# A change to a kernel

A Trainium2 kernel in raw Bass. Each change is traced through the code before it is run; then its result is given, and at the end why.

## The inputs

From the reference program:

~~~python
kernel_name = 'mk_xattn_ffn_d2_seqx_r4_82c9ed'
~~~

The reference program's inputs, by name, type and shape:

~~~text
x: float32 [16, 128, 512]
ctx_2048: float32 [16, 128, 512]
pos_BxS2: int32 [16, 128]
itok_BxS_4096_4607: int32 [16, 128]
L0_xattn_ln_w: float32 [512]
L0_xattn_ln_b: float32 [512]
L0_xattn_wq: float32 [2048, 512]
L0_xattn_wq_scale: float32 []
L0_xattn_q_in_scale: float32 [512]
L0_xattn_wqx: float32 [2048, 512]
L0_xattn_wqx_scale: float32 []
L0_xattn_qx_in_scale: float32 [512]
L0_xattn_wk: float32 [1024, 512]
L0_xattn_wk_scale: float32 []
L0_xattn_k_in_scale: float32 [512]
L0_xattn_wv: float32 [1024, 512]
L0_xattn_wv_scale: float32 []
L0_xattn_v_in_scale: float32 [512]
L0_xattn_w_kv_x: float32 [2048, 512]
L0_xattn_qln_w: float32 [128]
L0_xattn_qln_b: float32 [128]
L0_xattn_kln_w: float32 [128]
L0_xattn_kln_b: float32 [128]
L0_xattn_qxln_w: float32 [128]
L0_xattn_qxln_b: float32 [128]
L0_xattn_kxln_w: float32 [128]
L0_xattn_kxln_b: float32 [128]
L0_xattn_wproj: float32 [512, 4096]
L0_xattn_proj_w_scale: float32 []
L0_xattn_proj_in_scale: float32 []
L0_xattn_proj_smooth: float32 [4096]
L0_ffn_Wg: float32 [512, 8]
L0_ffn_w1: float32 [8, 512, 2048]
L0_ffn_w2: float32 [8, 2048, 512]
L1_xattn_Wq: float32 [2048, 512]
L1_xattn_Wk: float32 [512, 512]
L1_xattn_Wv: float32 [512, 512]
L1_xattn_Wo: float32 [512, 2048]
L1_xattn_q_norm_w: float32 [128]
L1_xattn_k_norm_w: float32 [128]
L1_ffn_router_w: float32 [8, 512]
L1_ffn_w1: float32 [8, 704, 512]
L1_ffn_w2: float32 [8, 512, 352]
~~~

## The kernel

This version passes the check below. Parts that the changes do not touch are left out, as marked.

~~~python
from contextlib import ExitStack
import numpy as np
import concourse.bass as bass
from concourse import mybir
ALU = mybir.AluOpType
ACT = mybir.ActivationFunctionType
AX_X = mybir.AxisListType.X
F32 = mybir.dt.float32
F16 = mybir.dt.float16
BF16 = mybir.dt.bfloat16
U16 = mybir.dt.uint16
U32 = mybir.dt.uint32
I32 = mybir.dt.int32
P = 128
B = 16
DM = 512
KT = DM // P
HD = 128
T = B * P
E = 8
RW = DM + 1 + E
FILL = E
PAD = E * T
# ... lines 24 to 26 left out
class Chain:
    def __init__(self, eng, sem):
        self.eng, self.sem, self.n = eng, sem, 0
    def add(self, ins):
        ins.then_inc(self.sem, 1)
        self.n += 1
# ... lines 33 to 43 left out
class Space:
    def __init__(self, nc, ctx, tag):
        self.nc, self.ctx, self.tag, self.sems = nc, ctx, tag, []
    def sb(self, name, shape, dt):
        return self.ctx.enter_context(self.nc.sbuf_tensor(f"{self.tag}_{name}", shape, dt))
    def ps(self, name, shape, dt=F32):
        return self.ctx.enter_context(self.nc.psum_tensor(f"{self.tag}_{name}", shape, dt))
    def sem(self, name):
        self.sems.append(self.ctx.enter_context(self.nc.semaphore(f"{self.tag}_{name}")))
        return self.sems[-1]
# ... lines 54 to 67 left out
CAP = 640
SLOTS = E * CAP
TILES = SLOTS // P
TRASH = SLOTS
# ... lines 72 to 79 left out
NORM_JOBS = [t for t, j in enumerate(JOBS) if "V" not in j]
V_JOBS = [t for t, j in enumerate(JOBS) if "V" in j]
# ... lines 82 to 84 left out
CAT_HEAD = [0, 4, 16, 20, 8, 12, 24, 28]
K_NAMES = ["K0", "K1", "KX0", "KX1"]
V_NAMES = ["V0", "V1", "VX0", "VX1"]
# ... lines 88 to 94 stand in the diff
def run_pipeline(eng, plan, jobs, score_at, chain=None, unroll=1, head=1):
    def do(stage, b, k, q):
        if not (isinstance(b, int) and b < 0):
            stage(b, k) if unroll == 1 else stage(b, k, q % 2)
    def slot(b, t, q, inputs=True):
        for kind, off, stage in plan:
            if kind == "in":
                if inputs and off == t and not (isinstance(b, int) and b == B - 1):
                    do(stage, b + 1, 0, q + 1)
                elif inputs and off == t + jobs and not (isinstance(b, int) and b == 0):
                    do(stage, b, 0, q)
                continue
            for late in range(4):
                u = t + late * jobs - off
                if kind == "job" and 0 <= u < jobs:
                    do(stage, b - late, u, q + late)
                elif kind != "job" and u in score_at:
                    a = score_at.index(u)
                    if kind == "att" or a == len(score_at) - 1:
                        do(stage, b - late, a, q + late)
    for t in range(2 * jobs):
        for kind, off, stage in plan:
            if kind == "in" and off == t:
                do(stage, 0, 0, 0)
    for b in range(unroll * head):
        for t in range(jobs):
            slot(b, t, b)
    if chain:
        chain.clear()
    with eng.Fori(head, B // unroll - 1) as i:
        for q in range(unroll):
            for t in range(jobs):
                slot(i * unroll + q, t, q)
        if chain:
            chain.clear()
    for b in range(B - unroll, B):
        for t in range(jobs):
            slot(b, t, b)
    for t in range(jobs, score_at[-1] + max(off for _, off, _ in plan) + 1):
        slot(B - 1, t, B - 1, inputs=False)
def layer0_attention(nc, I, x1_dram, disp, fill, spare, scattered):
    with ExitStack() as ctx:
# ... lines 137 to 142 left out
        ident = s.sb("ident", [P, P], F32)
# ... lines 144 to 146 left out
        wsc = s.sb("wsc", [P, 4, KT], F32)
        bsc = s.sb("bsc", [P, 4, KT], F32)
        isc = s.sb("isc", [P, 4, KT], F32)
# ... lines 150 to 154 left out
        xr, xrT = lent[:, 0:RW], lent[:, RW + 7:RW + 7 + DM]
# ... lines 156 to 159 left out
        trash = table[:, 3 * B * E:3 * B * E + 2 * B].rearrange("p (k b) -> p b k", b=B)
        rst = s.sb("rst", [P, 6], F32)
        rmv = s.sb("rmv", [P, 2], F32)
        rsl = s.sb("rsl", [P, 4], F32)
        rf = s.sb("rf", [P, 8, E], F32)
        rlg, rex, rtop, roh, rpos, rover, rhit, rlim = (rf[:, n, :] for n in range(8))
        rc = s.sb("rc", [P, 8], F32)
        rnb, rsum, rinv = (rc[:, n:n + 1] for n in range(3))
        rbest, rslot = rc[:, 4:6], rc[:, 6:8]
# ... lines 169 to 171 left out
        sidx = s.sb("sidx", [P, 2], U32)
# ... lines 173 to 185 left out
        xn = s.sb("xn", [P, DM], F32)
        y0 = s.sb("y0", [P, 4, KT, P], BF16)
# ... lines 188 to 208 left out
        SCB = s.ps("scb", [P, DM])
# ... lines 210 to 213 left out
        sem = {n: s.sem(n) for n in (
            "small", "ready", "wconv_act", "wconv_pool", "wconv_dve", "wx_hi", "gchain", "dchain", "achain",
            "x_in", "c_in", "x_stat", "x_scal", "x_norm", "x_tr", "x_t", "y_act", "y_pool", "xq", "xq_ok", "cx_hi", "cx_lo",
            "mm", "stat", "scal", "norm", "v_ok", "qtr", "q_ok",
            "score", "max", "exp", "rinv", "pnorm", "ptr", "p_ok", "pv", "oy", "cq", "proj",
            "xres", "x1", "out", "filled", "disp_filled", "rconst", "r_stat", "r_scal", "r_norm", "r_tr", "r_t",
# ... lines 220 to 231 left out
        before = [max((m for m in range(n) if buf[m] == x), default=None) for n, x in enumerate(buf)]
# ... lines 233 to 271 left out
        def _(sp):
            def x_load(b, k):
                if isinstance(b, int) and b == 0:
                    sp.dma_start(small[:], I["small"]).then_inc(sem["small"], 16)
                    sp.dma_start(ident[:], I["ident"]).then_inc(sem["small"], 16)
                    sp.dma_start(pair0[:], I["route_consts"][:, 3 * B * E:3 * B * E + 2]).then_inc(sem["small"], 16)
# ... lines 278 to 280 left out
                sp.dma_start(xt[:], I["x"][b, :, :]).then_inc(sem["x_in"], 16)
                sp.dma_start(cx[:], I["ctxT"][b, :, :].rearrange("(k p) t -> p k t", p=P)).then_inc(sem["c_in"], 16)
# ... lines 283 to 285 left out
            def weights(b, t):
# ... lines 287 to 292 left out
                if isinstance(b, int) and b == 0 and t == NJ:
# ... lines 294 to 298 left out
                    for n in range(4):
                        sp.dma_start(disp[n * TILES // 4 * P:(n + 1) * TILES // 4 * P, :].rearrange("(c p) d -> p c d", p=P),
                                     empty[:].unsqueeze(1).to_broadcast([P, TILES // 4, RW])).then_inc(sem["disp_filled"], 16)
            def residual(b, a):
                if a == 5:
                    sp.wait_ge(sem["x1"], b + 1)
                    sp.dma_start(xres[:], I["x"][b, :, :]).then_inc(sem["xres"], 16)
            def store(b, k):
                sp.wait_ge(sem["x1"], b + 2)
                sp.dma_start(x1_dram[b, :, :], x1b[:]).then_inc(sem["out"], 16)
                for dst in fill:
                    sp.dma_start(dst[bass.ds(b * FILL * P, FILL * P), :].rearrange("(c p) d -> p c d", c=FILL),
                                 empty[:].unsqueeze(1).to_broadcast([P, FILL, RW])).then_inc(sem["filled"], 16)
            run_pipeline(sp, [("job", 0, lambda b, t: weights(b, t + 1)), ("att", 5, residual), ("end", 10, store), ("in", 1, x_load)],
                         NJ, SCORE_AT, head=HEAD)
            sp.wait_ge(sem["out"], 16 * (B + 1))
            for dst in spare:
                sp.dma_start(dst, empty[:, 0:dst.shape[1]]).then_inc(sem["filled"], 16)
            sp.wait_ge(sem["filled"], 16 * (B * len(fill) + len(spare)))
        @block.tensor
        def _(pe):
            def x_transpose(b, k):
# ... lines 321 to 329 left out
            def project(b, t):
# ... lines 331 to 356 left out
                mm.then_inc(sem["mm"], 1)
            def q_transpose(b, t):
# ... lines 359 to 367 left out
            def scores(b, a):
# ... lines 369 to 377 left out
            def p_transpose(b, a):
# ... lines 379 to 387 left out
                if a in (0, NA - 1):
                    nxt = b + (2 if a == 0 else 3)
                    pe.wait_ge(sem["x_t"], min(nxt, B) if isinstance(b, int) else nxt)
# ... lines 391 to 393 left out
            def pv(b, a):
# ... lines 395 to 403 left out
                mm.then_inc(sem["pv"], 1)
            def out_project(b, a):
# ... lines 406 to 418 left out
            def r_transpose(b, k):
                pe.wait_ge(sem["p_ok"], kept(4, b + 1))
                if isinstance(b, int) and b == B - 1:
                    pe.wait_ge(sem["r_pos"], b)
                pe.wait_ge(sem["r_norm"], b + 1)
                for c in range(KT):
                    mm = pe.transpose(PTB[:, c * P:(c + 1) * P], xr[:, c * P:(c + 1) * P], ident[:])
                mm.then_inc(sem["r_tr"], 1)
            def r_logits(b, k):
# ... lines 428 to 432 left out
                mm.then_inc(sem["r_lgt"], 1)
            def r_prefix(b, k):
                pe.wait_ge(sem["p_ok"], kept(7, b + 1))
# ... lines 436 to 444 stand in the diff
            ch = Chain(dve, sem["dchain"])
            dve.sem_inc(sem["x1"], 1)
            dve.sem_inc(sem["out"], 16)
# ... lines 448 to 450 left out
            ch.add(dve.tensor_scalar(isc[:], cols[:, 2:6, :], 1.0 / QS, None, ALU.mult))
# ... lines 452 to 460 left out
            ch.link(dve.tensor_scalar(empty[:, DM:DM + 1], pair0[:, 0:1], -float(TRASH), 0.5, ALU.add, ALU.mult))
# ... lines 462 to 494 left out
                dve.wait_ge(sem["mm"], at(t, NJ, b))
# ... lines 496 to 513 left out
            def row_scale(b, a):
                dve.wait_ge(sem["exp"], at(a, NA, b))
                dve.reciprocal(ri[:, a % 2, :], rs[:, a % 2, :]).then_inc(sem["rinv"], 1)
            def o_quant(b, a):
                dve.wait_ge(sem["pv"], at(a, NA, b))
# ... lines 519 to 566 left out
            def r_slots(b, k):
# ... lines 568 to 576 left out
                dve.tensor_tensor(sidx[:], rslot, trash[:, bass.ds(b, 1), :].rearrange("p o k -> p (o k)"), ALU.min)\
                   .then_inc(sem["r_slot"], 1)
            def x_quant_of(n):
                return lambda b, k: x_quant(b, n)
            run_pipeline(dve, [("att", 2, row_scale), ("att", 1, smax), ("att", 6, o_quant), ("end", 10, final), ("end", 10, r_stats),
                               *(("in", at_, x_quant_of(n)) for n, at_ in enumerate(X_QUANT_AT)), ("job", 0, stats),
                               ("job", 0, convert), ("in", 3, x_stats), ("end", 16, r_scores), ("end", 18, r_pick),
                               ("end", 20, r_slots)], NJ, SCORE_AT, ch, head=HEAD)
        @block.scalar
        def _(act):
            act.wait_ge(sem["ready"], 1)
            def x_norm(b, k):
# ... lines 589 to 591 left out
                act.activation(xn[:], xt[:], ACT.Identity, bias=xsc[:, 7:8], scale=xsc[:, 5:6])\
                   .then_inc(sem["x_norm"], 1)
            def x_back(b, k):
                act.wait_ge(sem["x_tr"], b + 1)
                act.activation(xn[:], PTB[:], ACT.Copy).then_inc(sem["x_t"], 1)
            def y_part(b, k):
                act.wait_ge(sem["x_t"], b + 1)
                if not (isinstance(b, int) and b == 0):
                    act.wait_ge(sem["xq_ok"], 4 * b)
# ... lines 601 to 607 stand in the diff
                if not (isinstance(b, int) and b == 0):
                    act.wait_ge(sem["mm"], at(JOBS.index("VX1"), NJ, b - 1))
                act.activation(cx_hi[:], cx[:], ACT.Copy).then_inc(sem["cx_hi"], 1)
            def v_keep(b, t):
                if t in v_no:
                    src = MMB[BANK[t]]
                    i = V_NAMES.index(JOBS[t])
                    act.wait_ge(sem["mm"], at(t, NJ, b))
                    if not (isinstance(b, int) and b == 0):
                        act.wait_ge(sem["pv"], at(2 * i + 1 if i == 0 else {1: 5, 2: 3, 3: 7}[i], NA, b - 1))
                    col = 3 if "X" in JOBS[t] else 4
                    act.activation(vt[:, i, :], src[:], ACT.Copy, scale=scal[:, col:col + 1])\
                       .then_inc(sem["v_ok"], 1)
            def normalise(b, t):
# ... lines 622 to 628 left out
                for i in range(4):
                    ins = act.activation(nrm[:, n % 2, i * P:(i + 1) * P], src[:, i * P:(i + 1) * P], ACT.Identity,
                                         bias=sc_t[:, n % 2, 3, i:i + 1], scale=sc_t[:, n % 2, 2, i:i + 1])
                ins.then_inc(sem["norm"], 1)
            def q_keep(b, t):
# ... lines 634 to 649 left out
                act.activation(out, QTB[:], ACT.Identity, bias=hw[:, w + 1:w + 2],
                               scale=hw[:, w:w + 1]).then_inc(sem["q_ok"], 1)
            def exps(b, a):
# ... lines 653 to 655 left out
                for i in range(4):
                    ins = act.activation(pr[:, a % 2, i * P:(i + 1) * P], SCB[:, i * P:(i + 1) * P], ACT.Exp,
                                         bias=nb[:, a % 2, i:i + 1], scale=1.0, accum_out=rs[:, a % 2, i:i + 1])
                ins.then_inc(sem["exp"], 1)
            def p_keep(b, a):
                act.wait_ge(sem["ptr"], at(a, NA, b))
                if not (isinstance(b, int) and b == 0 and a < 2):
                    act.wait_ge(sem["pv"], at(a - 2, NA, b))
                act.activation(pT[:, a % 2, :], PTB[:], ACT.Copy).then_inc(sem["p_ok"], 1)
# ... lines 665 to 671 left out
            def r_norm(b, k):
                act.wait_ge(sem["r_scal"], b + 1)
                if not (isinstance(b, int) and b == 0):
                    act.wait_ge(scattered, 32 * b)
                act.activation(xr[:, 0:DM], x1b[:], ACT.Identity, bias=rsl[:, 3:4], scale=rsl[:, 1:2])\
                   .then_inc(sem["r_norm"], 1)
            def r_keep(b, k):
                act.wait_ge(sem["r_tr"], b + 1)
                act.activation(xrT, PTB[:], ACT.Copy).then_inc(sem["r_t"], 1)
            def r_exp(b, k):
                act.wait_ge(sem["r_max"], b + 1)
                act.activation(rex, rlg, ACT.Exp, bias=rnb, scale=1.0, accum_out=rsum).then_inc(sem["r_exp"], 1)
# ... lines 684 to 691 left out
        def _(pool):
# ... lines 693 to 712 left out
            def y_part_of(n):
                def y_part(b, k):
                    pool.wait_ge(sem["x_t"], b + 1)
                    if not (isinstance(b, int) and b == 0):
# ... lines 717 to 728 stand in the diff
                    if not (isinstance(b, int) and b == 0 and n == 0):
                        pool.wait_ge(sem["xq_ok"], at(n - 1, 4, b))
                    ch.add(pool.tensor_tensor(xqs[:], xq[:, n, :, :], in_scale(n), ALU.mult))
                return x_scaled
            def x_high_of(n):
                def x_high(b, k):
                    if not (isinstance(b, int) and b == 0):
                        last_use = max(t for t, name in enumerate(JOBS) if name[:-1] == SETS[n])
                        pool.wait_ge(sem["mm"], at(last_use, NJ, b - 1))
# ... lines 738 to 758 left out
            def pnorm(b, a):
                pool.wait_ge(sem["rinv"], at(a, NA, b))
# ... lines 761 to 770 left out
            def r_scatter(b, k):
                pool.wait_ge(sem["r_slot"], b + 1)
                pool.wait_ge(sem["disp_filled"], 16 * 4)
                ch.link(pool.tensor_tensor(rsl[:, 0:1], mone[:, 0:1], mone[:, 0:1], ALU.mult))
                for n in range(2):
                    pool.indirect_dma_start(
                        out=disp, out_offset=bass.IndirectOffsetOnAxis(ap=sidx[:, n:n + 1], axis=0),
                        in_=xr, in_offset=None).then_inc(scattered, 16)
# ... lines 779 to 790 left out
            pool.wait_ge(scattered, 32 * B)
# ... lines 792 to 837 left out
def layer0_experts(nc, I, disp, x_dram, added, w, wo, sincos, w1_dram, w2_dram):
    with ExitStack() as ctx:
        s = Space(nc, ctx, "e0")
        ident = s.sb("ident", [P, P], F32)
# ... lines 842 to 867 left out
        Y = [s.ps(f"y{n}", [P, DM]) for n in range(TPE)]
# ... lines 869 to 994 left out
        def _(act):
# ... lines 996 to 1031 left out
            def unit_high(n):
                act.wait_ge(staged[n % 2], 16 * (n // 2 + 1))
                act.activation(target1(w, wo, UNITS1[n], 0), st3[:, n % 2, :, :], ACT.Copy, scale=WS).then_inc(u_hi, 1)
            def body(e, last):
# ... lines 1036 to 1038 left out
                for c in range(FC):
# ... lines 1040 to 1052 left out
                    if first(e) and c == FC - 2:
                        act.wait_ge(args, 1)
                        act.activation(sincos[:, 0, :, :], sincos[:, 0, :, :], ACT.Sin).then_inc(rope_ok, 1)
                        act.activation(sincos[:, 1, :, :], sincos[:, 1, :, :], ACT.Sin).then_inc(rope_ok, 1)
# ... lines 1057 to 1061 left out
                for i in range(3, TPE):
                    ins = act.activation(yb[:, i, :], Y[i][:], ACT.Copy, scale=g_now[:, i:i + 1])
                ins.then_inc(ya_ok, 1)
# ... lines 1065 to 1074 left out
        def _(dve):
# ... lines 1076 to 1146 left out
            def body(e, last):
                dve.wait_ge(ya_ok, e + 1)
                dve.wait_ge(yv_ok, e + 1)
                dve.tensor_copy(g_now[:], gate[:, bass.ds(e * TPE, TPE)]).then_inc(g_ok, 1)
# ... lines 1151 to 1167 left out
                for i in range(3):
                    ins = dve.tensor_scalar(yb[:, i, :], Y[i][:], g_now[:, i:i + 1], None, ALU.mult)
                ins.then_inc(yv_ok, 1)
# ... lines 1171 to 1180 left out
        def _(pool):
# ... lines 1182 to 1192 left out
            def add_rows(e):
# ... lines 1194 to 1196 left out
                for i in range(TPE):
                    pool.indirect_dma_start(
                        out=x_dram, out_offset=bass.IndirectOffsetOnAxis(ap=r_now[:, i:i + 1], axis=0),
                        in_=yb[:, i, :], in_offset=None, compute_op=ALU.add).then_inc(added, 16)
# ... lines 1201 to 1210 left out
            scale_tile = ws_tile[:, 0:1].unsqueeze(2).to_broadcast([P, 2, DM])
            ch.link(pool.memset(ws_tile[:], WS))
            convert2(0, 0)
            ch.clear()
            experts(pool, body)
# ... lines 1216 to 1222 stand in the diff
        H = HD // 2
        nw = s.sb("nw", [P, 4, HD], F32)
        half = s.sb("half", [P, 8], F32)
# ... lines 1226 to 1232 left out
        xn = s.sb("xn", [P, DM], F32)
# ... lines 1234 to 1247 left out
        pr = s.sb("pr", [P, 2, 4, KEYS], F32)
        pq = [s.sb(f"pq{n}", [P, 2, 2, 4, P], F16) for n in ("h", "l")]
        pT = [s.sb(f"p{n}", [P, 2, 2, DM], F16) for n in ("h", "l")]
# ... lines 1251 to 1257 stand in the diff
        table = s.sb("table", [P, 3 * B * E + 2 * B + TILES], F32)
        wg = s.sb("wg", [P, KT, E], F32)
        iota_e = table[:, 0:E]
        trash = table[:, 3 * B * E:3 * B * E + B]
        tile_no = table[:, 3 * B * E + 2 * B:3 * B * E + 2 * B + TILES]
        rst = s.sb("rst", [P, 6], F32)
        rmv = s.sb("rmv", [P, 2], F32)
        rsl = s.sb("rsl", [P, 4], F32)
        rf = s.sb("rf", [P, 5, E], F32)
        rlg, rex, rtop, roh, rhit = (rf[:, n, :] for n in range(5))
        rc = s.sb("rc", [P, 10], F32)
        rnb, rsum, rinv = (rc[:, n:n + 1] for n in range(3))
        rbest, rslot, rtwo = rc[:, 4:6], rc[:, 6:8], rc[:, 8:10]
# ... lines 1271 to 1277 stand in the diff
        MMB = [s.ps(f"mm{n}", [P, DM]) for n in range(MM_BANKS)]
        RB = s.ps("rb", [P, DM])
        SCB = s.ps("scb", [P, 4, KEYS])
        OVB = s.ps("ovb", [P, DM])
        PRB = s.ps("prb", [P, DM])
        sem = {n: s.sem(n) for n in (
            "small", "ready", "dchain", "gchain", "x_in", "c_in", "x_stat", "x_scal", "x_norm",
            "x_hi", "x_lo", "c_hi", "c_lo", "tabs", "mm", "stat", "scal", "rot", "rsum", "norm", "qhi", "qlo",
# ... lines 1286 to 1291 stand in the diff
        def at(k, per, b):
            return b * per + (k + 1)
        def is0(b, k=0, below=1):
            return isinstance(b, int) and b == 0 and k < below
# ... lines 1296 to 1300 left out
        def _(sp):
            def x_load(b, k, q):
                if is0(b):
                    sp.dma_start(nw[:], I["norm_w1"]).then_inc(sem["small"], 16)
# ... lines 1305 to 1307 left out
                sp.dma_start(xt[:], x2_dram[b, :, :]).then_inc(sem["x_in"], 16)
                sp.dma_start(cx[:], I["ctxT"][b, :, :].rearrange("(k p) t -> p k t", p=P)).then_inc(sem["c_in"], 16)
# ... lines 1310 to 1313 left out
            def residual(b, a, q):
                sp.wait_ge(sem["x3"], b + 1)
                sp.dma_start(xres[:], x2_dram[b, :, :]).then_inc(sem["xres"], 16)
            def store(b, k, q):
                sp.wait_ge(sem["x3"], b + 2)
                sp.dma_start(x3_dram[b, :, :], x3b[:]).then_inc(sem["out"], 16)
            def p_turn(b, a, q):
                for half, done in ((0, "phi"), (1, "plo")):
                    sp.wait_ge(sem[done], at(a, NA1, b))
                    if half == 0:
                        sp.wait_ge(sem["pv"], at(a - 2, NA1, b) + 2)
# ... lines 1325 to 1333 left out
                        sp.wait_ge(sem["mm"], at(NJ1 - 1, NJ1, b - 2))
# ... lines 1335 to 1353 left out
            sp.wait_ge(sem["out"], 16 * (B + 1))
        @block.tensor
        def _(pe):
            pe.sem_inc(sem["pv"], 2)
# ... lines 1358 to 1362 left out
            def project(b, t, q):
# ... lines 1364 to 1378 left out
                mm.then_inc(sem["mm"], 1)
            def scores(b, a, q):
# ... lines 1381 to 1390 left out
            def pv(b, a, q):
# ... lines 1392 to 1398 left out
                mm.then_inc(sem["pv"], 1)
            def out_project(b, a, q):
# ... lines 1401 to 1403 left out
                for i in range(4):
                    mm = products(PRB[:], [o[:, a % 2, i * P:(i + 1) * P] for o in oT],
                                  [x[:, 4 * a + i, :] for x in wo], a == 0 and i == 0, a == NA1 - 1 and i == 3)
                mm.then_inc(sem["proj"], 1)
            def r_transpose(b, k, q):
                if is0(b):
                    pe.wait_ge(sem["rconst"], 16 * 4)
                else:
# ... lines 1412 to 1418 stand in the diff
                for c in range(KT):
                    mm = pe.matmul(RB[:, 0:E], xrT[:, c * P:(c + 1) * P], wg[:, c, :], start=(c == 0), stop=(c == KT - 1))
                mm.then_inc(sem["r_lgt"], 1)
            def r_prefix(b, k, q):
                pe.wait_ge(sem["r_mask"], b + 1)
                if not is0(b):
                    pe.wait_ge(sem["r_sum"], b)
                pe.matmul(RB[:, 0:E], up16[:, 0, :], rm[:, 0, :], start=True, stop=False)
                pe.matmul(RB[:, 0:E], up16[:, 1, :], rm[:, 1, :], start=False, stop=True).then_inc(sem["r_px"], 1)
            run_pipeline(pe, [("job", 0, project), ("att", 0, scores),
                              ("att", 5, pv), ("att", 6, out_project), ("end", 11, r_transpose), ("end", 13, r_logits),
                              ("end", 15, r_prefix)], NJ1, SCORE1, None, 2, HEAD1)
            pe.wait_ge(sem["r_sum"], B)
            pe.wait_ge(sem["r_pos"], B)
            pe.matmul(RB[:, E:2 * E], up16[:, 1, :], rm[:, 1, :], start=True, stop=True).then_inc(sem["r_cnt"], 1)
        @block.vector
        def _(dve):
# ... lines 1436 to 1447 left out
            def x_low(b, k, q):
# ... lines 1449 to 1451 left out
                dve.tensor_tensor(xq[1][:], xn[:], xq[0][:], ALU.subtract).then_inc(sem["x_lo"], 1)
# ... lines 1453 to 1459 left out
            def stats(b, t, q):
# ... lines 1461 to 1463 left out
                dve.wait_ge(sem["mm"], at(t, NJ1, b))
                job, n = norm_no[t], norm_no[t] % 2
                if not is0(b, job, 2):
                    dve.wait_ge(sem["norm"], at(job - 2, NN1, b))
                dve.wait_ge(sem["tabs"], b + 1)
                for i in range(4):
                    ins = dve.bn_stats(st[:, n, i, :, :].rearrange("p o s -> p (o s)"), src[:, i * P:(i + 1) * P])
                    ch.add(ins) if i < 3 else ins.then_inc(sem["stat"], 1)
                tab = {0: 1, 1: 2}.get(job, 0)
                x4 = src[:].rearrange("p (h d) -> p h d", h=4)
# ... lines 1474 to 1476 left out
                dve.tensor_tensor(r2[:, n, :, :].rearrange("p h (a d) -> p h a d", a=2), swapped,
                                  tabs[:, q, tab, 1, :].rearrange("p (a d) -> p a d", a=2).unsqueeze(1)
                                  .to_broadcast([P, 4, 2, H]), ALU.mult).then_inc(sem["rot"], 1)
# ... lines 1480 to 1491 left out
            def row_scale(b, a, q):
# ... lines 1493 to 1496 left out
                dve.tensor_scalar(ri[:, a % 2, :], ri[:, a % 2, :], PS, None, ALU.mult).then_inc(sem["rinv"], 1)
            def p_low(b, a, q):
# ... lines 1499 to 1501 left out
                for i in range(4):
                    ins = dve.scalar_tensor_tensor(out=pq[1][:, a % 2, :, i, :],
# ... lines 1504 to 1506 left out
                    ch.add(ins) if i < 3 else ins.then_inc(sem["plo"], 1)
# ... lines 1508 to 1520 left out
            def r_stats(b, k, q):
                if is0(b):
# ... lines 1523 to 1527 left out
                ch.link(dve.bn_stats(rst[:], x3b[:]))
                dve.bn_aggr(rmv[:], rst[:]).then_inc(sem["r_stat"], 1)
            def r_scores(b, k, q):
                dve.wait_ge(sem["r_lgt"], b + 1)
                dve.tensor_copy(rlg, RB[:, 0:E]).then_inc(sem["r_lg"], 1)
                dve.wait_ge(sem["r_lg"], b + 1)
                ch.add(dve.tensor_reduce(rnb, rlg, AX_X, ALU.max, negate=True))
                ch.link(dve.max(rtop, rlg))
                dve.max_index(rix[:], rtop, rlg).then_inc(sem["r_top"], 1)
                dve.wait_ge(sem["r_top"], b + 1)
                ch.link(dve.tensor_copy(rbest, rix[:, 0:2]))
                ch.link(dve.tensor_scalar(roh, iota_e, rbest[:, 0:1], None, ALU.is_equal))
                dve.scalar_tensor_tensor(out=rm[:, 0, :], in0=iota_e, scalar=rbest[:, 1:2], in1=roh,
# ... lines 1541 to 1547 stand in the diff
                for n in range(2):
                    ins = dve.scalar_tensor_tensor(out=rhit, in0=iota_e, scalar=rbest[:, n:n + 1], in1=RB[:, 0:E],
# ... lines 1550 to 1556 stand in the diff
                               ("end", 16, r_slots)], NJ1, SCORE1, ch, 2, HEAD1)
            tt, ts = dve.tensor_tensor, dve.tensor_scalar
            start, count, whole, jump = (seg[:, n, :] for n in range(4))
            ch.link(ts(count[:, 0:E], iota_e, -float(T), None, ALU.mult))
            dve.wait_ge(sem["r_cnt"], 1)
            ch.link(tt(count[:, 0:E], RB[:, E:2 * E], count[:, 0:E], ALU.add))
# ... lines 1563 to 1565 left out
            ch.link(ts(jump[:, 0:E], whole[:, 0:E], -float(P), float(T), ALU.mult, ALU.add))
            for e in range(E):
                ch.link(tt(start[:, e + 1:e + 2], start[:, e:e + 1], whole[:, e:e + 1], ALU.add))
            ch.link(tt(te[:], tile_no.unsqueeze(2).to_broadcast([P, TILES, E]),
                       start[:, 1:E + 1].unsqueeze(1).to_broadcast([P, TILES, E]), ALU.is_ge))
            ch.link(dve.tensor_reduce(tef[:, 0, :], te[:, :, 0:E - 1], AX_X, ALU.add))
            ch.add(dve.tensor_copy(expert_of_tile[:], tef[0:1, 0, :]))
            ch.add(tt(tile_oh[:], tef[:, 0, :].unsqueeze(2).to_broadcast([P, TILES, E]),
# ... lines 1574 to 1581 left out
        def _(act):
# ... lines 1583 to 1589 left out
            def x_high(b, k, q):
# ... lines 1591 to 1593 left out
                act.activation(xq[0][:], xn[:], ACT.Copy).then_inc(sem["x_hi"], 1)
            def c_high(b, k, q):
                act.wait_ge(sem["c_in"], 16 * (b + 1))
                if not (isinstance(b, int) and b < 2):
                    act.wait_ge(sem["mm"], at(JOBS1.index("VC"), NJ1, b - 2))
                act.activation(src_hi[:, q, 0, :, :], cx[:], ACT.Copy).then_inc(sem["c_hi"], 1)
            def v_high(b, t, q):
                if t in v_no:
                    act.wait_ge(sem["mm"], at(t, NJ1, b))
                    if not (isinstance(b, int) and b < 2):
                        act.wait_ge(sem["pv"], at(NA1 - 1, NA1, b - 2) + 2)
                    act.activation(v[0][:, q, v_no[t], :], MMB[BANK1[t]][:], ACT.Copy, scale=1.0 / WS)\
                       .then_inc(sem["vhi"], 1)
            def normalise(b, t, q):
                if t in v_no:
                    return
                job, n = norm_no[t], norm_no[t] % 2
                act.wait_ge(sem["rsum"], at(job, NN1, b))
                if not is0(b, job, 2):
                    act.wait_ge(sem["qlo"], at(job - 2, NN1, b))
                for i in range(4):
                    ins = act.activation(nrm[:, n, i * P:(i + 1) * P], r1[:, n, i, :], ACT.Copy,
                                         scale=sc[:, n, 1, i:i + 1])
                ins.then_inc(sem["norm"], 1)
            def q_high(b, t, q):
# ... lines 1619 to 1624 left out
                act.activation(nq[0][:, n % 2, :], nrm[:, n % 2, :], ACT.Copy).then_inc(sem["qhi"], 1)
            def exps(b, a, q):
# ... lines 1627 to 1629 left out
                if not is0(b, a, 1):
                    act.wait_ge(sem["rinv"], at(a - 1, NA1, b))
                for i in range(4):
                    ins = act.activation(pr[:, a % 2, i, :], SCB[:, i, :], ACT.Exp, bias=nb[:, i:i + 1],
                                         scale=1.0, accum_out=rs[:, i:i + 1])
                ins.then_inc(sem["exp"], 1)
            def p_high(b, a, q):
                act.wait_ge(sem["rinv"], at(a, NA1, b))
                if not is0(b, a, 2):
                    act.wait_ge(turned[0][a % 2], 16 * at(a // 2 - 1, NA1 // 2, b))
                for i in range(4):
                    ins = act.activation(pq[0][:, a % 2, :, i, :], pr[:, a % 2, i, :].rearrange("p (c t) -> p c t", c=2),
                                         ACT.Copy, scale=ri[:, a % 2, i:i + 1])
                ins.then_inc(sem["phi"], 1)
            def o_high(b, a, q):
                act.wait_ge(sem["pv"], at(a, NA1, b) + 2)
                act.wait_ge(sem["proj"], at(a - 2, NA1, b) + 2)
# ... lines 1647 to 1655 stand in the diff
                act.activation(xrT[:], RB[:], ACT.Copy).then_inc(sem["r_t"], 1)
            def r_exp(b, k, q):
                act.wait_ge(sem["r_top"], b + 1)
                act.activation(rex, rlg, ACT.Exp, bias=rnb, scale=1.0)
                act.activation(rtwo, rtop[:, 0:2], ACT.Exp, bias=rnb, scale=1.0, accum_out=rsum).then_inc(sem["r_exp"], 1)
# ... lines 1661 to 1667 stand in the diff
                               ("end", 10, r_norm), ("end", 12, r_keep), ("end", 15, r_exp), ("end", 17, r_gates)],
                         NJ1, SCORE1, None, 2, HEAD1)
        @block.gpsimd
        def _(pool):
# ... lines 1672 to 1689 left out
            def tables(b, k, q):
                if not (isinstance(b, int) and b < 2):
                    pool.wait_ge(sem["rot"], at(NN1 - 1, NN1, b - 2))
                for n, (kind, which) in enumerate(((0, 1), (1, 0), (1, 1))):
                    for part in range(2):
                        f = sincos[:, 1 - part, bass.ds(b + which * B, 1), :].rearrange("p o h -> p (o h)")
                        ins = pool.tensor_tensor(tabs[:, q, n, part, :].rearrange("p (a h) -> p a h", a=2),
                                                 nw[:, 2 * kind + part, :].rearrange("p (a h) -> p a h", a=2),
                                                 f.unsqueeze(1).to_broadcast([P, 2, H]), ALU.mult)
                        ch.add(ins) if (n, part) != (2, 1) else ins.then_inc(sem["tabs"], 1)
            def scales(b, t, q):
                if t in v_no:
                    return
                job, n = norm_no[t], norm_no[t] % 2
                pool.wait_ge(sem["stat"], at(job, NN1, b))
                if not is0(b, job, 2):
                    pool.wait_ge(sem["norm"], at(job - 2, NN1, b))
# ... lines 1707 to 1714 left out
                pool.wait_ge(sem["rot"], at(job, NN1, b))
                pool.wait_ge(sem["scal"], at(job, NN1, b))
                pool.tensor_tensor(r1[:, n, :, :], r1[:, n, :, :], r2[:, n, :, :], ALU.add).then_inc(sem["rsum"], 1)
            def r_scale(b, k, q):
                pool.wait_ge(sem["r_stat"], b + 1)
                c = [rsl[:, i:i + 1] for i in range(4)]
# ... lines 1721 to 1724 left out
            def r_scatter(b, k, q):
                pool.wait_ge(sem["r_px"], b + 1)
                if is0(b):
                    pool.wait_ge(sem["r_first"], 1)
                pool.tensor_tensor(rm[:, 1, :], rm[:, 1, :], rm[:, 0, :], ALU.add).then_inc(sem["r_sum"], 1)
                pool.wait_ge(sem["r_slot"], b + 1)
                pool.wait_ge(sem["r_gate"], b + 1)
# ... lines 1732 to 1742 stand in the diff
        w1 = [s.sb(f"w1{n}", [P, E, KT, 2, INTER], F16) for n in ("h", "l")]
        w2 = [s.sb(f"w2{n}", [P, E, IC, DM], F16) for n in ("h", "l")]
        ident = s.sb("ident", [P, P], F32)
        xb = s.sb("xb", [P, 2, RW], F32)
        gall = s.sb("gall", [P, 2, E], F32)
        gate = s.sb("gate", [P, 2], F32)
        row = s.sb("row", [P, TILES], U32)
        r_now = s.sb("r_now", [P, 2], U32)
# ... lines 1751 to 1784 left out
        def _(sp):
            sp.dma_start(ident[:], I["ident"]).then_inc(cin, 16)
# ... lines 1787 to 1798 left out
        def _(pe):
            pe.sem_inc(xtr, 2)
            pe.wait_ge(cin, 16)
            def x_transpose(i, q):
# ... lines 1803 to 1839 left out
        def _(act):
            act.sem_inc(y_free, 1)
            def load(i, q):
                at = act.value_load(row_of_tile[0:1, bass.ds(i, 1)], min_val=0, max_val=PAD)
                act.dma_start(xb[:, q, :], disp[bass.ds(at, P), :]).then_inc(x_in[q], 16)
            def x_high(i, q):
                act.wait_ge(xtr, i + 3)
                act.wait_ge(gu, i + 1)
                act.activation(xT[0][:, q, :, :].rearrange("p k t -> p (k t)"), XTB[:], ACT.Copy).then_inc(xhi, 1)
# ... lines 1849 to 1851 left out
            def silu_gate(i, q):
                act.wait_ge(gu, i + 3)
                act.wait_ge(act_ok, i + 1)
                act.activation(sg[:, q, :], GB[q][:], ACT.Silu, scale=1.0 / WS).then_inc(silu, 1)
            def a_high(i, q):
                act.wait_ge(atr, i + 1)
                act.wait_ge(yd, i + 1)
                act.activation(aT[0][:, q, :, :].rearrange("p c t -> p (c t)"), ATB[:], ACT.Copy).then_inc(ahi, 1)
            def y_evict(i, q):
                act.wait_ge(yd, i + 3)
                act.wait_ge(y_free, i + 1)
                act.activation(yb[:, q, :], YB[q][:], ACT.Copy, scale=1.0 / (WS * WS)).then_inc(yev, 1)
# ... lines 1864 to 1868 left out
        def _(dve):
# ... lines 1870 to 1875 left out
            def x_low(i, q):
# ... lines 1877 to 1879 left out
                dve.tensor_copy(row[:, bass.ds(i, 1)], xb[:, q, DM:DM + 1]).then_inc(r_ok, 1)
# ... lines 1881 to 1896 left out
        def _(pool):
# ... lines 1898 to 1901 left out
            def add_rows(i, q):
# ... lines 1903 to 1908 left out
                pool.indirect_dma_start(
                    out=x_dram, out_offset=bass.IndirectOffsetOnAxis(ap=r_now[:, q:q + 1], axis=0),
                    in_=yb[:, q, :], in_offset=None, compute_op=ALU.add).then_inc(added, 16)
# ... lines 1912 to 1919 left out
def program(nc, I, outs):
    with ExitStack() as ctx:
        s = Space(nc, ctx, "all")
        expert_of_tile = s.sb("expert_of_tile", [1, TILES], I32)
        row_of_tile = s.sb("row_of_tile", [1, TILES + 1], I32)
        tile_oh = s.sb("tile_oh", [P, TILES, E], F32)
        scattered, added0, added1 = (ctx.enter_context(nc.semaphore(n)) for n in ("scattered", "added0", "added1"))
        def dram(name, shape, dt=F32):
            return nc.dram_tensor(name, shape, dt, kind="Internal").ap()
        def tokens(x):
            return x[0:T, :].rearrange("(b p) d -> b p d", p=P)
        x2, x4 = dram("x2", (T + CAP, DM)), dram("x4", (T + P, DM))
        w1_dram = [dram(f"w1{n}", (E, P, KT, 2 * INTER), F16) for n in ("h", "l")]
        w2_dram = [dram(f"w2{n}", (E, P, IC, DM), F16) for n in ("h", "l")]
        disp0, disp1 = dram("disp0", (TRASH + 2 * T, RW)), dram("disp1", (PAD + P, RW))
        layer0_attention(nc, I, tokens(x2), disp0, [disp1], [x2[T + n * P:T + (n + 1) * P, :] for n in range(TPE)] + [x4[T:T + P, :], disp1[PAD:PAD + P, :]], scattered)
        with ExitStack() as held:
            keep = Space(nc, held, "l1")
            w = [keep.sb(f"w{n}", [P, len(W_NAMES), KT, DM], F16) for n in ("h", "l")]
# ... lines 1939 to 1945 stand in the diff
    import concourse.bacc as _bacc
    from concourse.bass_utils import run_bass_kernel_spmd as _run
    def lay(name, transpose=None):
# ... lines 1949 to 1989 left out
    ins, maps = {}, {}
    for n, v in arrays.items():
        maps["in_" + n] = v = np.ascontiguousarray(v)
        ins[n] = nc.dram_tensor("in_" + n, v.shape, mybir.dt.from_np(v.dtype), kind="ExternalInput").ap()
# ... lines 1994 to 1997 left out
~~~

## The check

Each version is built for the chip and then run in the instruction-level simulator with its race detector on. The run must end, and the outputs must be finite and agree with the reference within bounds. A version can fail by a data race, a semaphore race, a deadlock, NaN or inf, wrong values, a read of memory that it has not written, or a refusal by the build. The simulator fills memory that was never written with NaN and refuses most reads of bytes that still belong to an earlier tile.

## Change 1, to the kernel above

~~~diff
--- before.py
+++ after.py
@@ -88,7 +88,8 @@
 KV_OF = [0, 0, 2, 2, 1, 1, 3, 3]
 SCORE_AT = [6 + 2 * a for a in range(NA)]
 X_QUANT_AT = [9, 13]
-SETS = ["K", "V", "Q", "QX"]
+SETS = ["K", "Q", "V", "QX"]
+SCALE_OF = [0, 2, 1, 3]
 MM_BANKS = 3
 BANK = [t % MM_BANKS for t in range(NJ - 1)] + [1]
 BEFORE = [max(u for u in range(-NJ, t) if BANK[u % NJ] == BANK[t]) for t in range(NJ)]
@@ -436,9 +437,9 @@
                 pe.wait_ge(sem["r_mask"], b + 1)
                 pe.matmul(PTB[:, 0:E], up16[:, 0, :], rm[:, 0, :], start=True, stop=False)
                 pe.matmul(PTB[:, 0:E], up16[:, 1, :], rm[:, 1, :], start=False, stop=True).then_inc(sem["r_px"], 1)
-            run_pipeline(pe, [("end", 14, r_transpose), ("end", 16, r_logits), ("end", 20, r_prefix),
-                              ("job", 3, q_transpose), ("job", 0, project), ("att", 0, scores),
-                              ("att", 3, p_transpose), ("att", 5, pv), ("att", 9, out_project), ("in", 6, x_transpose)],
+            run_pipeline(pe, [("job", 3, q_transpose), ("job", 0, project), ("att", 0, scores),
+                              ("att", 3, p_transpose), ("att", 5, pv), ("att", 9, out_project), ("in", 6, x_transpose),
+                              ("end", 14, r_transpose), ("end", 16, r_logits), ("end", 20, r_prefix)],
                          NJ, SCORE_AT, head=HEAD)
         @block.vector
         def _(dve):
@@ -601,7 +602,7 @@
                 for n in range(2, 4):
                     for c in range(KT):
                         ins = act.activation(y0[:, n, c, :], xn[:, c * P:(c + 1) * P], ACT.Identity,
-                                             bias=bsc[:, n, c:c + 1], scale=wsc[:, n, c:c + 1])
+                                             bias=bsc[:, SCALE_OF[n], c:c + 1], scale=wsc[:, SCALE_OF[n], c:c + 1])
                 ins.then_inc(sem["y_act"], 1)
             def ctx_split(b, k):
                 act.wait_ge(sem["c_in"], 16 * (b + 1))
@@ -717,12 +718,12 @@
                         pool.wait_ge(sem["xq_ok"], 4 * b - 2)
                     ch.link(pool.tensor_tensor(xsc[:, 0:1], mone[:, 0:1], mone[:, 0:1], ALU.mult))
                     for c in range(KT):
-                        ins = pool.tensor_scalar(y0[:, n, c, :], xn[:, c * P:(c + 1) * P], wsc[:, n, c:c + 1],
-                                                 bsc[:, n, c:c + 1], ALU.mult, ALU.add)
+                        ins = pool.tensor_scalar(y0[:, n, c, :], xn[:, c * P:(c + 1) * P], wsc[:, SCALE_OF[n], c:c + 1],
+                                                 bsc[:, SCALE_OF[n], c:c + 1], ALU.mult, ALU.add)
                         ch.add(ins) if c < KT - 1 else ins.then_inc(sem["y_pool"], 1)
                 return y_part
             def in_scale(n):
-                return isc[:, n, :].unsqueeze(2).to_broadcast([P, KT, P])
+                return isc[:, SCALE_OF[n], :].unsqueeze(2).to_broadcast([P, KT, P])
             def x_scaled_of(n):
                 def x_scaled(b, k):
                     pool.wait_ge(sem["xq"], at(n // 2, 2, b))
@@ -1216,7 +1217,7 @@
             add_rows(E - 1)
             ch.clear()
             pool.wait_ge(added, 16 * TPE * E)
-def layer1_attention(nc, I, x2_dram, x3_dram, w, wo, sincos, disp, scattered, expert_of_tile, row_of_tile, tile_oh):
+def layer1_attention(nc, I, x2_dram, x3_dram, w, wo, sincos, disp, expert_of_tile, row_of_tile, tile_oh):
     with ExitStack() as ctx:
         s = Space(nc, ctx, "a1")
         SCALE = float(HD) ** -0.5
@@ -1251,7 +1252,7 @@
         oT = [s.sb(f"o{n}", [P, 2, DM], F16) for n in ("h", "l")]
         xres = s.sb("xres", [P, DM], F32)
         x3b = s.sb("x3b", [P, DM], F32)
-        xr = s.sb("xr", [P, RW], F32)
+        xr = s.sb("xr", [P, 2, RW], F32)
         xrT = s.sb("xrT", [P, DM], F32)
         ident = s.sb("ident", [P, P], F32)
         upper32 = s.sb("upper32", [P, P], F32)
@@ -1271,7 +1272,7 @@
         rix = s.sb("rix", [P, E], U32)
         rm = s.sb("rm", [P, 2, E], F16)
         up16 = s.sb("up16", [P, 2, P], F16)
-        sidx = s.sb("sidx", [P, 2], U32)
+        sidx = s.sb("sidx", [P, 2, 2], U32)
         seg = s.sb("seg", [P, 4, E + 1], F32)
         te = s.sb("te", [P, TILES, E], F32)
         tef = s.sb("tef", [P, 2, TILES], F32)
@@ -1286,6 +1287,7 @@
             "vhi", "vlo", "score", "max", "exp", "rinv", "phi", "plo", "turning", "pv", "ohi", "olo", "proj", "xres",
             "x3", "out", "rconst", "r_first", "r_stat", "r_scal", "r_norm", "r_tr", "r_t", "r_lgt", "r_lg", "r_top",
             "r_exp", "r_rinv", "r_gate", "r_mask", "r_px", "r_pos", "r_slot", "r_sum", "r_cnt")}
+        r_sent = [s.sem(f"r_sent{i}") for i in range(2)]
         x_turned = [s.sem(f"x_turned_{n}") for n in ("h", "l")]
         q_turned = [[s.sem(f"q_turned_{n}{i}") for i in range(2)] for n in ("h", "l")]
         turned = [[s.sem(f"turned_{n}{i}") for i in range(2)] for n in ("h", "l")]
@@ -1412,7 +1414,7 @@
                     pe.wait_ge(sem["r_pos"], b)
                 pe.wait_ge(sem["r_norm"], b + 1)
                 for c in range(KT):
-                    mm = pe.transpose(RB[:, c * P:(c + 1) * P], xr[:, c * P:(c + 1) * P], ident[:])
+                    mm = pe.transpose(RB[:, c * P:(c + 1) * P], xr[:, q, c * P:(c + 1) * P], ident[:])
                 mm.then_inc(sem["r_tr"], 1)
             def r_logits(b, k, q):
                 pe.wait_ge(sem["r_t"], b + 1)
@@ -1541,7 +1543,7 @@
                                          op0=ALU.is_equal, op1=ALU.add).then_inc(sem["r_mask"], 1)
             def r_inverse(b, k, q):
                 dve.wait_ge(sem["r_exp"], b + 1)
-                ch.add(dve.tensor_scalar(xr[:, DM:DM + 1], trash[:, bass.ds(b, 1)], -float(TRASH), 0.5, ALU.add, ALU.mult))
+                ch.add(dve.tensor_scalar(xr[:, q, DM:DM + 1], trash[:, bass.ds(b, 1)], -float(TRASH), 0.5, ALU.add, ALU.mult))
                 dve.reciprocal(rinv, rsum).then_inc(sem["r_rinv"], 1)
             def r_slots(b, k, q):
                 dve.wait_ge(sem["r_px"], b + 1)
@@ -1550,7 +1552,7 @@
                                                    op0=ALU.is_equal, op1=ALU.mult, accum_out=rslot[:, n:n + 1])
                     ch.link(ins) if n == 0 else ins.then_inc(sem["r_pos"], 1)
                 dve.wait_ge(sem["r_pos"], b + 1)
-                dve.tensor_copy(sidx[:], rslot).then_inc(sem["r_slot"], 1)
+                dve.tensor_copy(sidx[:, q, :], rslot).then_inc(sem["r_slot"], 1)
             run_pipeline(dve, [("job", 2, q_low), ("in", 5, x_low), ("att", 1, smax),
                                ("att", 3, p_low), ("att", 2, row_scale), ("job", 0, stats), ("job", 1, v_low), ("att", 5, o_low),
                                ("end", 7, final), ("end", 7, r_stats), ("in", 3, x_stats), ("end", 14, r_scores), ("end", 16, r_inverse),
@@ -1647,9 +1649,9 @@
                 act.activation(oT[0][:, a % 2, :], OVB[:], ACT.Copy, scale=1.0 / PS).then_inc(sem["ohi"], 1)
             def r_norm(b, k, q):
                 act.wait_ge(sem["r_scal"], b + 1)
-                if not is0(b):
-                    act.wait_ge(scattered, 32 * (B + b))
-                act.activation(xr[:, 0:DM], x3b[:], ACT.Identity, bias=rsl[:, 3:4], scale=rsl[:, 1:2])\
+                if not (isinstance(b, int) and b < 2):
+                    act.wait_ge(r_sent[q], 16 * (b - q))
+                act.activation(xr[:, q, 0:DM], x3b[:], ACT.Identity, bias=rsl[:, 3:4], scale=rsl[:, 1:2])\
                    .then_inc(sem["r_norm"], 1)
             def r_keep(b, k, q):
                 act.wait_ge(sem["r_tr"], b + 1)
@@ -1661,7 +1663,7 @@
             def r_gates(b, k, q):
                 act.wait_ge(sem["r_rinv"], b + 1)
                 act.wait_ge(sem["r_exp"], b + 1)
-                act.activation(xr[:, DM + 1:RW], rex, ACT.Copy, scale=rinv).then_inc(sem["r_gate"], 1)
+                act.activation(xr[:, q, DM + 1:RW], rex, ACT.Copy, scale=rinv).then_inc(sem["r_gate"], 1)
             run_pipeline(act, [("in", 2, c_high), ("att", 2, p_high),
                                ("job", 1, normalise), ("att", 1, exps), ("job", 1, q_high),
                                ("att", 5, o_high), ("job", 1, v_high), ("in", 4, x_norm), ("in", 4, x_high),
@@ -1732,11 +1734,12 @@
                 ch.link(pool.tensor_tensor(rsl[:, 0:1], half[:, 0:1], half[:, 0:1], ALU.mult))
                 for n in range(2):
                     pool.indirect_dma_start(
-                        out=disp, out_offset=bass.IndirectOffsetOnAxis(ap=sidx[:, n:n + 1], axis=0),
-                        in_=xr[:], in_offset=None).then_inc(scattered, 16)
+                        out=disp, out_offset=bass.IndirectOffsetOnAxis(ap=sidx[:, q, n:n + 1], axis=0),
+                        in_=xr[:, q, :], in_offset=None).then_inc(r_sent[q], 16)
             run_pipeline(pool, [("in", 2, c_low), ("job", 0, scales), ("in", 3, x_scale), ("in", 5, tables), ("end", 8, r_scale),
                                 ("end", 18, r_scatter)], NJ1, SCORE1, ch, 2, HEAD1)
-            pool.wait_ge(scattered, 2 * 32 * B)
+            for q in range(2):
+                pool.wait_ge(r_sent[q], 32 * (B // 2))
 def layer1_experts(nc, I, disp, expert_of_tile, row_of_tile, tile_oh, x_dram, added, w1_dram, w2_dram):
     with ExitStack() as ctx:
         s = Space(nc, ctx, "e1")
@@ -1939,7 +1942,7 @@
             wo = [keep.sb(f"wo{n}", [P, 16, DM], F16) for n in ("h", "l")]
             sincos = keep.sb("sincos", [P, 2, 2 * B, HD // 2], F32)
             layer0_experts(nc, I, disp0, x2, added0, w, wo, sincos, w1_dram, w2_dram)
-            layer1_attention(nc, I, tokens(x2), tokens(x4), w, wo, sincos, disp1, scattered, expert_of_tile, row_of_tile, tile_oh)
+            layer1_attention(nc, I, tokens(x2), tokens(x4), w, wo, sincos, disp1, expert_of_tile, row_of_tile, tile_oh)
         layer1_experts(nc, I, disp1, expert_of_tile, row_of_tile, tile_oh, x4, added1, w1_dram, w2_dram)
         copy_out(nc, x4, outs[0])
 def kernel(**a):
~~~

### Trace

1. Hunks in order.
- Constants: `SETS` becomes K, Q, V, QX; `SCALE_OF = [0, 2, 1, 3]` is new.
- Layer 0 PE plan: the three `r_*` entries move to the end of the slot order (PTB).
- Act `y_part`, pool `y_part`, `in_scale`: `wsc`, `bsc`, `isc` are indexed by `SCALE_OF[n]`.
- `layer1_attention` loses the argument `scattered`.
- `xr` becomes [P, 2, RW] and `sidx` [P, 2, 2]; new semaphores `r_sent0`, `r_sent1`.
- `r_transpose`, `r_inverse`, `r_slots`, `r_gates`, `r_scatter` use slot q.
- Act `r_norm`: the wait `scattered >= 32 * (B + b)` becomes `r_sent[q] >= 16 * (b - q)` for b >= 2.
- Pool's closing wait and the call site follow.

2. Do the scale tables follow the permutation? The host tables stay in the order K, V, Q, QX. Set 1 is now Q and takes scale 2; set 2 is V and takes scale 1; 0 and 3 stay. The printed readers `wsc`, `bsc` and `in_scale` are all permuted. `x_high_of` finds its last use by `SETS[n]`, so it follows the name. The full-width `isc` build writes in table order, which fits indexed reads. How `project` picks its set is left out. No mismatch is printed.

3. Does the new PE order in layer 0 tangle PTB? Taking 8 values of a from `CAT_HEAD`, and 16 jobs from the eight K/V names plus eight queries, the last score slot is 20. The router entries fall in slots 34, 36 and 40, which are 2, 4 and 8 modulo 16. `p_transpose` falls in odd slots 9 + 2a, and `x_transpose` in slot 6 modulo 16. So no two PTB users share a slot, and moving entries within a slot does not swap them. `r_transpose` waits `kept(4, b + 1)`, whose transpose is at slot 25 + 8 = 33, before 34. This closes.

4. Does `r_sent[q]` count right? Each block adds 2 * 16 = 32 to its slot's semaphore. Block 2 (q = 0) waits 32, from block 0. Block 3 (q = 1) waits 16 * 2 = 32, from block 1. Block 8 waits 128 = four blocks 0, 2, 4, 6. Block 15 waits 16 * 14 = 224 = seven odd blocks 1 to 13. The final wait is 32 * 8 = 256 on each. `run_pipeline` passes `q + late` modulo 2 with `b - late`, which has the same parity. Each wait needs every increment issued so far on that semaphore, and the next increments come after the guarded write, so no partial mixture meets it. The DMA page of the Trainium skill asks for one semaphore per in-flight slot; that is what this is.

5. Are the doubled buffers safe on reuse? `xr[:, q, 0:DM]` is written by `r_norm(b)` after scatter b - 2. Column DM is written by `r_inverse(b)` after `r_exp`, which descends from `r_norm(b)`; the gates likewise. `sidx[:, q, :]` is written in `r_slots(b)` after `r_px`, also a descendant. Columns 0 to DM - 1, DM, and DM + 1 onward all have a writer before the scatter, ordered by `r_slot`, `r_gate` and the chain before them. These close. The growth is 2084 bytes for `xr` and 8 for `sidx`; the total cannot be formed.

6. The old wait also ordered block b behind everything pool did before scatter b - 1. Which other buffers leaned on it? In `r_scatter(b)` pool runs `pool.tensor_tensor(rm[:, 1, :], rm[:, 1, :], rm[:, 0, :], ALU.add).then_inc(sem["r_sum"], 1)`. It reads `rm[:, 0, :]`, which is a single buffer. DVE writes that buffer in `r_scores(b + 1)`: `dve.scalar_tensor_tensor(out=rm[:, 0, :], ...).then_inc(sem["r_mask"], 1)`.

7. Is that write ordered after that read? The printed waits in `r_scores` are `r_lgt`, `r_lg`, `r_top`, and its whole body is printed. Going back from `r_lgt(b + 1)`: `r_logits` waits `r_t`; `r_keep` waits `r_tr`; `r_transpose(b + 1)` waits `r_pos >= b + 1` and `r_norm >= b + 2`. `r_pos` comes from `r_slots(b)`, which waits `r_px(b)`. Pool's add waits the same `r_px(b)`, so the two are siblings. `r_norm(b + 1)` now waits only for scatter b - 1. The only printed loop wait on `r_sum` is in PE `r_prefix(b + 1)`, which waits `r_mask(b + 1)` as well, so it stands after the DVE write.

8. Could `r_scal(b + 1)`, also made by pool, give the order? That depends on pool's program order. With 16 `wo` rows and four per `a`, there are four query jobs. The tables for jobs 0 and 1 point to two K jobs, and there are V jobs such as `VC`, so NJ1 comes to 8, with the list itself left out. Let S be the last score slot. `r_scatter(b)` stands at S + 18. `r_scale(b + 1)` stands at S + 8 + 8 = S + 16, earlier in pool's stream. So `r_scal(b + 1)` says nothing about the add of block b.

9. Could other pool work order it? In steady state `scales` or `x_scale` after S + 18 might reach DVE before `r_scores(b + 1)` at S + 22, through `norm` or `x_norm`; that depends on the omitted SCORE1. Take the tail, with b = 14. Counted from block 15, `r_scatter(14)` is at S + 10 and `r_scores(15)` at S + 14. Jobs ended at slot 7, inputs are off, and the latest attention entry is at S + 6. Between them pool has nothing but `r_scatter(14)`. So no pool signal after the add can reach DVE.

10. Numbers for that trip: the DVE write of block 15 needs `r_lgt >= 16`, `r_pos >= 15` and `r_sent[1] >= 224`. None needs `r_sum >= 15`, which is the add of block 14. Before the change `r_norm(15)` waited `scattered >= 32 * 31`, which needed both scatters of block 14, issued only after the wait in `ch.link` on a Pool instruction later than that add. The architecture page of the Trainium skill says engines run in parallel and synchronise only through semaphores, so this read and this write are unordered.

11. Remaining single buffers. RB is held by `r_pos` before the next transpose. `rex`, `rnb` and `rlg`: act's `r_exp(b)` and `r_gates(b)` precede `r_keep(b + 1)` in act's FIFO; PE's `r_logits(b + 1)` waits for its `r_t`, DVE's `r_scores(b + 1)` for `r_lgt`, and act's `r_exp(b + 1)` for `r_top`. `rm[:, 1, :]` is read by `r_prefix(b + 1)` behind `r_sum`. `rsl[:, 0:1]` is rewritten by pool in `r_scatter` as a spacer, while `r_norm` reads columns 1 and 3. These close.

12. Weighing: the counts, slots and permutation hold on the printed lines. In the tail the `rm[:, 0, :]` write-after-read lost its only order when the wait moved back one block. On real timing the add would usually finish long before the write, so the values would likely be right, but a race detector needs an edge and none is printed. Left-out waits in `r_stats`, and the omitted job list, are the remaining doubt. The forecast is a data race between pool's add in `r_scatter(b)` and DVE's mask write in `r_scores(b + 1)`.

Verdict before the run: it fails with a data race (chance of passing: 24 in 100).

### Result

The version failed with a data race.

~~~text
RaceCondition: Single-core race (core 0)
WRITE(a1_rm) without proper synchronization with prior op READ(a1_rm) which is Pool instruction #2351, but this WRITE is only synchronized with Pool instructions through #2350.
Prior Instruction I-18201 :  PL TensorTensor wait:S[a1_r_px]>=14 out=[dt.float16@a1_rm_set+8:[[16, 128], [1, 8]]] in=[dt.float16@a1_rm_set+8:[[16, 128], [1, 8]], dt.float16@a1_rm_set:[[16, 128], [1, 8]]] op=AluOpType.add  update:S[a1_r_sum]++1
Current Instruction I-15687 : DVE TensorScalarPtr wait:S[a1_dchain]>=122 out=[dt.float16@a1_rm_set:[[16, 128], [1, 8]]] in=[dt.float32@a1_table_set:[[456, 128], [1, 8]], dt.float32@a1_rc_set+5:[[10, 128], [1, 1]], dt.float32@a1_rf_set+24:[[40, 128], [1, 8]]] op0=AluOpType.is_equal reverse0=False op1=AluOpType.add reverse1=False apply_transpose=False is_tensor_scalar_addr=False is_scalar_tensor_tensor=True is_tensor_tensor_scan=False negate_second_output=False  update:S[a1_r_mask]++1
~~~

## Trying a fix

Step 7 of the trace found this fault. In the message, Pool #2351, the prior instruction waiting r_px>=14, is block 13's add, reading a1_rm at offset 0; DVE's write there is block 14's mask, synchronised only through #2350. The repair must order that write after r_sum >= b.

~~~diff
--- before.py
+++ after.py
@@ -1531,4 +1531,6 @@
                 dve.bn_aggr(rmv[:], rst[:]).then_inc(sem["r_stat"], 1)
             def r_scores(b, k, q):
+                if not is0(b):
+                    dve.wait_ge(sem["r_sum"], b)
                 dve.wait_ge(sem["r_lgt"], b + 1)
                 dve.tensor_copy(rlg, RB[:, 0:E]).then_inc(sem["r_lg"], 1)
~~~

`r_scores(b)` now waits for all b adds, so `rm[:, 0, :]` is read before it is overwritten. The next `r_sum` increment needs `r_px(b)`, hence this block's mask and this wait, so the count is clean. Pool reaches the old add at slot S + 18, before S + 22, which makes deadlock unlikely. Scatters of neighbouring blocks into `disp` are now less ordered, but the two of one block never were. Left-out waits are the remaining doubt. Chance of passing: 87 in 100.

The patched version passed the check.

The run confirms that the patch cures the race and passes this check; it was not run on a chip. That the write is block 14's mask follows from the code; the message does not name it. The wait stands at the head of `r_scores`, so it also holds back the `rlg` copy and top search, which do not touch `rm[:, 0, :]`. Just before the `rm[:, 0, :]` write would do on the printed lines.

## Why change 1 failed

The deciding rule, from the code and the message, is that a write on one engine needs an ordering path, through semaphores, from another engine's earlier read of the same bytes. Before the change `scattered >= 32 * (B + b)` in `r_norm` gave one: it covered the scatters of block b - 1, which Pool issues only after the wait in `ch.link` on a Pool instruction later than that block's add. The Trainium skill's architecture page calls unsynchronised access to the same memory a real hazard, so a chip is exposed too; wrong values there are not run.

The trace in hindsight. The forecast was right, by the right cause. Steps 6 and 7 decided it. Step 9 worked blocks 14 and 15; the message names block 13's add, one pair earlier, so its tail example is the same fault but not the reported instance.

Steps 2, 3, 8 and 9 rest partly on left-out lines: `project`, `kept`, the job list and SCORE1. Step 11's word on `rsl[:, 0:1]` leans on the unprinted end of `r_scale`. The patched version keeps the permutation, the PE order, the `r_sent` counts and the slots, and adds only the `r_sum` wait; its pass settles the doubts of steps 2 and 3 for this check. The conclusion of steps 8 and 9, that no later Pool signal reaches DVE, is borne out by the message, for block 13's add.

To carry over. When a buffer is doubled and its wait moves back one more block, list every single buffer that the old wait also ordered, here `rm[:, 0, :]`, and find each one's own path from last read to next write, the drain after the loop included.
